# A change to a kernel

A Trainium2 kernel in raw Bass. Each change is traced through the code before it is run; then its result is given, and at the end why.

## The inputs

The reference program's inputs, by name, type and shape:

~~~text
x: float32 [64, 32, 128]
ctx_1024: float32 [64, 257, 128]
mask_BxS2_bk0: bool [64, 257]
L0_xattn_w_q: float32 [128, 128]
L0_xattn_w_kv: float32 [128, 256]
L0_xattn_w_proj: float32 [128, 128]
L0_xattn_w_rel: float32 [1, 16]
L0_attn_in_proj_w: float32 [512, 128]
L0_attn_dt_projs_weight: float32 [4, 256]
L0_attn_dt_projs_bias: float32 [4]
L0_attn_x_proj_w: float32 [2052, 256]
L0_attn_A: float32 [4, 128, 2]
L0_attn_D: float32 [4]
L0_attn_norm_B_w: float32 [256]
L0_attn_norm_C_w: float32 [256]
L0_attn_out_proj_w: float32 [128, 256]
L0_ffn_ln_gamma: float32 [128]
L0_ffn_ln_beta: float32 [128]
L0_ffn_mu: float32 [128, 16, 16]
L0_ffn_scale: float32 [1]
L0_ffn_w1: float32 [16, 128, 32]
L0_ffn_b1: float32 [16, 32]
L0_ffn_w2: float32 [16, 32, 128]
L0_ffn_b2: float32 [16, 128]
L1_xattn_Wq: float32 [128, 128]
L1_xattn_bq: float32 [128]
L1_xattn_Wk: float32 [128, 128]
L1_xattn_bk: float32 [128]
L1_xattn_Wv: float32 [128, 128]
L1_xattn_bv: float32 [128]
L1_xattn_Wo: float32 [128, 128]
L1_xattn_bo: float32 [128]
L1_attn_w_q: float32 [16, 64, 128]
L1_attn_w_k: float32 [16, 64, 128]
L1_attn_w_v: float32 [16, 64, 128]
L1_attn_w_o: float32 [1024, 128]
L1_ffn_tile_sigs: float32 [8, 128]
L1_ffn_W: float32 [8, 128, 128]
L1_ffn_b: float32 [8, 128]
~~~

## The kernel

This version passes the check below. Parts that the changes do not touch are left out, as marked.

~~~python
from contextlib import ExitStack
import numpy as np
import concourse.bass as bass
from concourse import mybir
F32 = mybir.dt.float32
U8 = mybir.dt.uint8
ALU = mybir.AluOpType
ACT = mybir.ActivationFunctionType
AX = mybir.AxisListType
P = 128
D = 128
B, N, S = 64, 32, 257
NB = P // N
T = B // NB
# ... lines 15 to 20 left out
    def sb(self, name, shape, dt=F32):
        return self.stack.enter_context(self.nc.sbuf_tensor(name, shape, dt))
# ... lines 23 to 34 left out
def later(n, first=0):
    return not isinstance(n, int) or n > first
def bc(ap, shape):
    return ap.broadcast_to(shape)
# ... lines 39 to 56 left out
def cross_attention_weights(k, d, ident):
    G, HG = 4, 4
    w_kv, pack = k.sb("xa_wkv", [P, 2 * D]), k.sb("xa_pack", [P, 3 * D + B + 5 * G + S + G * HG])
    at = [0]
    def part(n):
# ... lines 62 to 64 left out
        part(n) for n in (B, D, D, HG, HG, G, S, G * HG, HG, NB, P))
    first = [(w_kv[:, :], d["xa_wkv"]), (pack[:, :], d["xa_pack"])]
    return (w_kv, last_t, w_q, w_p, head_mask, q_mask, w_rel, rel, own_head, own_row, own_b, rep), first
def cross_attention(nc, d, weights, xres, ident, mv, rstd, nmr):
    G, HG = 4, 4
# ... lines 70 to 73 left out
    NT = B
    V0 = S
    with ExitStack() as stack:
# ... lines 77 to 109 left out
        q_ready, kcol_ready, kv_mm, kv_ready, s_mm, s_ready = (
            sem(n) for n in ("q_ready", "kcol_ready", "kv_mm", "kv_ready", "s_mm", "s_ready"))
        exp_ready, rinv_ready, prob_ready, plast_ready, pt_mm, pt_ready, pv_mm = (
            sem(n) for n in ("exp_ready", "rinv_ready", "prob_ready", "plast_ready", "pt_mm", "pt_ready", "pv_mm"))
        plt_mm, plt_ready, pvs_ready, out_mm, res_ready, stats_ready, moments_ready, mv_ready = (
            sem(n) for n in ("plt_mm", "plt_ready", "pvs_ready", "out_mm", "res_ready",
                             "stats_ready", "moments_ready", "mv_ready"))
# ... lines 117 to 121 left out
        def ahead(t, j, b, by):
            b += by
            return t + b // NB, (j + b // NB) % 2, b % NB
        def inside(t, b):
            return not isinstance(t, int) or 0 <= NB * t + b < NT
        def pairs(eng, slot):
# ... lines 128 to 131 left out
                for j in range(2):
                    for b in range(NB):
                        slot(i, j, b)
# ... lines 135 to 142 stand in the diff
        def _(sp):
            for r in range(R):
                sp.dma_start(ctx_t[:, r, :], ctx_b[:, r, :]).then_inc(ctx_in[r], 16)
# ... lines 146 to 152 left out
        def _(pe):
            def keys_values(t, j, b):
# ... lines 155 to 166 left out
            def scores(t, j, b):
# ... lines 168 to 172 left out
                if later(n):
                    pe.wait_ge(s_ready, G * n)
# ... lines 175 to 179 left out
            def turn(t, j, b):
                n, r = NB * t + b, ring(j, b)
                pe.wait_ge(prob_ready, n + 1)
                if later(n):
                    pe.wait_ge(pt_ready, n)
                for c in range(C):
                    for g in range(G):
                        last = nc.tensor.transpose(t_ps[:, c, g * P:g * P + P],
                                                   prob[:, r, g, c * P:c * P + P], ident[:, :])
                last.then_inc(pt_mm, 1)
# ... lines 190 to 201 left out
            def turn_last(t, j):
                pe.wait_ge(plast_ready, t + 1)
                pe.sem_inc(pe_past, 1)
                cols = p_last[:, j, :, :, :, :].rearrange("p u b g h -> p (u b g h)")
                for m in range(4):
                    last = nc.tensor.matmul(plt_ps[quarters(m), :], cols[:, quarters(m)], rep, start=True, stop=True)
                last.then_inc(plt_mm, 1)
            def project(t, i):
                pe.wait_ge(pvs_ready, HG * t + HG)
                pe.wait_ge(wv_ready, i + 1)
                pe.wait_ge(plt_ready, t + 1)
# ... lines 213 to 223 left out
                last.then_inc(xnt_mm, 1)
            def queries(q):
                pe.wait_ge(xnt_ready, q + 1)
# ... lines 227 to 255 stand in the diff
            last.then_inc(klast_mm, 1)
            keys_values(0, 0, 0)
            pe.wait_ge(id_in, 16)
# ... lines 259 to 262 left out
            keys_values(0, 0, 1)
# ... lines 264 to 270 left out
            scores(0, 0, 0)
            queries(1)
            turn_rows(2)
            keys_values(0, 0, 2)
            scores(0, 0, 1)
            queries(2)
            turn_rows(3)
# ... lines 278 to 283 stand in the diff
        def _(act):
            nc.scalar.preload_act_table(ACT.Sqrt)
            def roots(q):
# ... lines 287 to 295 left out
                if q >= 2:
                    act.wait_ge(qt_mm, q - 1)
                nc.scalar.copy(xn_t[:, q % 2, :], t_ps[:, q % 2, :]).then_inc(xnt_ready, 1)
# ... lines 299 to 310 stand in the diff
                                         accum_out=rsum[:, r, g:g + 1]).then_inc(exp_ready, 1)
            def turn(t, j, b):
                n = NB * t + b
                act.wait_ge(pt_mm, n + 1)
                if later(n, 1):
                    act.wait_ge(pv_mm, n - 1)
                nc.scalar.copy(p_t[:, b % 2, :, :], t_ps[:, :, :]).then_inc(pt_ready, 1)
# ... lines 318 to 326 stand in the diff
            act.wait_ge(klast_mm, 1)
            nc.scalar.copy(kv_last[:, :, :].rearrange("p a b -> p (a b)"), pv_ps[:, 0:2 * B]).then_inc(klast_ready, 1)
# ... lines 329 to 336 left out
            exps(0, 0, 0)
            queries(1)
            rows(2)
            exps(0, 0, 1)
# ... lines 341 to 346 left out
        def _(dve):
# ... lines 348 to 368 left out
            def copy_keys_values(t, j, b):
                n, r = NB * t + b, ring(j, b)
                dve.wait_ge(kv_mm, n + 1)
                if later(n, 7):
                    dve.wait_ge(pv_mm, n - 7)
                nc.vector.tensor_copy(kvs[:, r, :].rearrange("p (a s) -> p a s", a=2)[:, :, 0:SP_],
                                      kv_ps[:, :].rearrange("p (a s) -> p a s", a=2)).then_inc(kv_ready, 1)
            def scores(t, j, b):
                n, r = NB * t + b, ring(j, b)
                if later(n, 3):
                    dve.wait_ge(exp_ready, G * (n - 3))
                dve.wait_ge(s_mm, n + 1)
                dve.sem_inc(dve_past, 1)
                for g in range(G):
                    nc.vector.tensor_tensor_reduce(out=s_sb[:, b, g, :], in0=s_ps[:, g, 0:S], in1=nbias[:, g, :],
                                                   scale=1.0, scalar=3e38, op0=ALU.add, op1=ALU.min,
                                                   accum_out=nmax[:, r, g:g + 1]).then_inc(s_ready, 1)
# ... lines 386 to 399 left out
            def spread_last(t):
                dve.wait_ge(plt_mm, t + 1)
                if later(t):
                    dve.wait_ge(out_mm, t)
                nc.vector.tensor_tensor(pl_blk[:, :, :], plt_ps.rearrange("p (b q) -> p b q", b=NB),
                                        bc(own_b.rearrange("p (b o) -> p b o", o=1), (P, NB, N)), ALU.mult).then_inc(plt_ready, 1)
            def residual(t):
                dve.wait_ge(out_mm, t + 1)
                nc.vector.tensor_tensor(tile_at(xres, t), tile_at(xres, t), out_ps, ALU.add).then_inc(res_ready, 1)
            def output_stats(t):
                dve.wait_ge(res_ready, t + 1)
                dve.sem_inc(dve_past, 1)
                nc.vector.bn_stats(stats[:, :], tile_at(xres, t)).then_inc(stats_ready, 1)
            def output_moments(t):
                dve.wait_ge(stats_ready, t + 1)
                if later(t):
                    dve.wait_ge(mv_ready, t)
                dve.sem_inc(dve_past, 1)
                nc.vector.bn_aggr(moments[:, :], stats[:, :]).then_inc(moments_ready, 1)
            def keep_moments(t):
                dve.wait_ge(moments_ready, t + 1)
                nc.vector.tensor_copy(tile_at(mv, t), moments[:, :]).then_inc(mv_ready, 1)
# ... lines 422 to 445 stand in the diff
            dve.wait_ge(w_in, W_IN)
            for g in range(G):
                nc.vector.tensor_scalar(nbias[:, g, :], rel, w_rel[:, g:g + 1], None, ALU.mult).then_inc(nbias_ready, 1)
            input_stats(2)
            copy_keys_values(0, 0, 0)
            normalise(1)
            input_stats(3)
            copy_keys_values(0, 0, 1)
            dve.wait_ge(nbias_ready, G)
            scores(0, 0, 0)
            normalise(2)
            copy_keys_values(0, 0, 2)
# ... lines 458 to 465 stand in the diff
            keep_moments(T - 1)
        @block.gpsimd
        def _(pool):
            def scale(t, j, b):
                n, r = NB * t + b, ring(j, b)
                pool.wait_ge(rinv_ready, n + 1)
                nc.gpsimd.tensor_tensor(prob[:, r, :, :], prob[:, r, :, :],
                                        bc(rinv[:, r, :].rearrange("p (g o) -> p g o", o=1), (P, G, S)),
                                        ALU.mult).then_inc(prob_ready, 1)
            def last_column(t, j):
# ... lines 476 to 479 left out
                nc.gpsimd.tensor_tensor(p_last[:, j, j, :, :, :], bc(prob[:, NB * j:NB * j + NB, :, SP_:S], (P, NB, G, HG)),
                                        bc(own_row.rearrange("p (o u h) -> p o u h", o=1, u=1), (P, NB, G, HG)),
# ... lines 482 to 487 left out
            def queries(t, j):
                nc.gpsimd.tensor_tensor(q_blk[:, NB * j:NB * j + NB, :, :],
                                        bc(tile_at(q_all, t).rearrange("p (b o q) -> p b o q", b=NB, o=1), (P, NB, HG, N)),
                                        bc(q_mask.rearrange("p (o h u) -> p o h u", o=1, u=1), (P, NB, HG, N)),
# ... lines 492 to 496 left out
            def slot(i, j, b):
                t = i * 2 + j
                if inside(t, b + 1):
# ... lines 500 to 506 stand in the diff
                    queries(t + 2, j)
            pool.wait_ge(w_in, W_IN)
# ... lines 509 to 511 left out
            nc.gpsimd.tensor_tensor(v_last_x[:, :, :], bc(kv_last[:, 1, :].rearrange("p (b o) -> p b o", o=1), (P, B, G * HG)),
                                    bc(own_head.rearrange("p (o h) -> p o h", o=1), (P, B, G * HG)), ALU.mult).then_inc(vlx_ready, 1)
# ... lines 514 to 522 left out
def state_space_weights(k, d):
    H = 4
    w_in, w_x, w_out = k.sb("ss_win", [P, 4 * P]), k.sb("ss_wx", [P, 2, 2, 2, H, P]), k.sb("ss_wout", [P, 2, D])
    w_dt = k.sb("ss_wdt", [P, 2, 2 * H])
    dt_bias = k.sb("ss_dtb", [P, H])
    a_in, nb, ncw, d_col = k.sb("ss_a", [P, H, 2]), k.sb("ss_nb", [P, 2]), k.sb("ss_nc", [P, 2]), k.sb("ss_d", [P, 2])
    loads = [(w_in[:, :], d["ss_win"]), (w_x[:, :, :, :, :, :], d["ss_wx"]), (w_out[:, :, :], d["ss_wout"]),
             (w_dt[:, :, 0:H], d["ss_wdt"]), (w_dt[:, :, H:2 * H], d["ss_ind"]),
             (dt_bias[:, :], d["ss_dtb"].broadcast_to((P, H))), (a_in[:, :, :], d["ss_a"]),
             (nb[:, :], d["ss_nb"]), (ncw[:, :], d["ss_nc"]), (d_col[:, :], d["ss_d"])]
    return (w_in, w_x, w_out, w_dt, dt_bias, a_in, nb, ncw, d_col), loads
def state_space(nc, d, weights, xres, ident, mv, rstd, nmr):
    H, SUB, Q = 4, 2, 512
    CH = 2
    CT = T // CH
# ... lines 538 to 544 stand in the diff
        sem = lambda name: k.sem("ss_" + name)
        (w_in, w_x, w_out, w_dt, dt_bias, a_in, nb, ncw, d_col), w_ld, W_LD = weights
        a_sq, a_abs, a_m2r, a_2i = k.sb("ss_asq", [P, H, 2]), k.sb("ss_aabs", [P, H]), k.sb("ss_am2r", [P, H]), k.sb("ss_a2i", [P, H])
        ones, eps6, one = k.sb("ss_ones", [P, P]), k.sb("ss_eps", [P, 1]), k.sb("ss_one", [P, 1])
        xs, sz = k.sb("ss_xs", [P, 2, CN]), k.sb("ss_sz", [P, 2, CN])
        a_r, a_i = k.sb("ss_ar", [P, H, CN]), k.sb("ss_ai", [P, 2, H, CN])
        w, v, c_pl = k.sb("ss_w", [P, 2, H, CN]), k.sb("ss_v", [P, 2, H, CN]), k.sb("ss_c", [P, 2, H, CN])
# ... lines 552 to 558 stand in the diff
        def part(n):
            at[0] += n
            return room[:, at[0] - n:at[0]]
        xn = [part(P) for _ in range(2)]
        xnt = part(CN)
        m_b, d_b, r_b = ([part(Q) for _ in range(2)] for _ in range(3))
        dg_t, dg_s = ([part(Q).rearrange("p (t n) -> p t n", t=TS) for _ in range(2)] for _ in range(2))
        ss_b = [part(Q) for _ in range(SUB)]
        bank = [k.ps(f"ss_bank{i}", [P, Q]) for i in range(8)]
# ... lines 568 to 582 stand in the diff
        block = stack.enter_context(nc.Block())
        def span(s):
            return slice(s * Q, s * Q + Q)
        def steps(plane):
            dims = "r h" if len(plane.shape) == 4 else "h"
            return plane.rearrange(f"p {dims} (b l) -> p {dims} b l", l=N)
        @block.tensor
        def _(pe):
            pe.wait_ge(set_ready, 7)
            with pe.Fori(0, CH) as c:
# ... lines 593 to 596 left out
                for s in range(SUB):
                    pe.wait_ge(xnt_ready, SUB * c + s + 1)
                    for j in range(4):
# ... lines 600 to 602 left out
                        nc.tensor.matmul(bank[2 + n % 4][:, :], w_in[:, j * P:j * P + P], xnt[:, span(s)],
# ... lines 604 to 645 left out
                for s in range(SUB):
                    pe.wait_ge(ssb_ready, SUB * c + s + 1)
# ... lines 648 to 650 left out
                for u in range(U):
# ... lines 652 to 654 left out
                    if u >= 4:
                        pe.wait_ge(w_ready, U * c + u - 3)
# ... lines 657 to 659 left out
                    last.then_inc(sbc_mm, 1)
                def c_square_sums(u):
                    s, h = units[u]
                    for r in range(2):
                        pe.wait_ge(c_ready, 4 * (U * c + u) + 2 * r + 1)
                        last = nc.tensor.matmul(bank[4 + 2 * s + h // 2][64 * (h % 2):64 * (h % 2) + 64, :], ones[:, 0:64],
                                                sq[:, r, :], start=(r == 0), stop=(r == 1))
                    last.then_inc(ssc_mm, 1)
                pe.wait_ge(w_ready, U * (c + 1))
                pe.wait_ge(a_i_ready, U * (c + 1))
                for u, (s, h) in enumerate(units):
                    if u >= 2:
                        pe.wait_ge(c_ready, 4 * (U * c + u - 1))
                    for r in range(2):
                        for kb in range(2):
                            last = nc.tensor.matmul(bank[2 * (u % 2) + r][:, :], w_x[:, kb, 1, r, h, :], xs[:, kb, span(s)],
                                                    start=(kb == 0), stop=(kb == 1))
                        last.then_inc(c_mm, 1)
                    if u >= 1:
                        c_square_sums(u - 1)
                c_square_sums(U - 1)
# ... lines 681 to 690 stand in the diff
                        last.then_inc(y_mm, 1)
                for s in range(SUB):
                    pe.wait_ge(y_ready, 2 * SUB * c + 2 * s + 2)
                    pe.wait_ge(rc_ready, 4 * (c + 1))
# ... lines 695 to 698 left out
                    last.then_inc(o_mm, 1)
        @block.scalar
        def _(act):
# ... lines 702 to 705 left out
            with act.Fori(0, CH) as c:
                nc.scalar.preload_act_table(ACT.Silu)
                act.wait_ge(chunk_done, c + 1)
                for s in range(SUB):
                    act.wait_ge(xnt_mm, CT * c + TS * s + TS)
                    nc.scalar.copy(xnt[:, span(s)], bank[s][:, :]).then_inc(xnt_ready, 1)
                for s in range(SUB):
                    for j in range(4):
                        act.wait_ge(in_mm, U * c + 4 * s + j + 1)
                        nc.scalar.activation((xs if j < 2 else sz)[:, j % 2, span(s)], bank[2 + j][:, :],
# ... lines 716 to 733 left out
                for u, (s, h) in enumerate(units):
# ... lines 735 to 742 left out
                    else:
                        for sub in range(SUB):
                            act.wait_ge(ssb_mm, U * c + H * sub + H)
# ... lines 746 to 750 left out
                    if u >= 1:
                        s1, h1 = units[u - 1]
                        act.wait_ge(a_i_ready, U * c + u)
                        nc.scalar.mul(a_i[:, 0, h1, span(s1)], a_i[:, 1, h1, span(s1)], -1.0).then_inc(a_n_ready, 1)
                for s in range(SUB):
                    act.wait_ge(sst_mm, SUB * c + s + 1)
# ... lines 757 to 761 left out
                nc.scalar.mul(a_i[:, 0, H - 1, span(SUB - 1)], a_i[:, 1, H - 1, span(SUB - 1)], -1.0).then_inc(a_n_ready, 1)
                act.wait_ge(sc_ready, c + 1)
                for u in range(1, U, 2):
                    s, h = units[u]
                    if u >= 2:
                        act.wait_ge(sbc_mm, U * c + u - 1)
# ... lines 768 to 770 left out
                act.wait_ge(sbc_mm, U * (c + 1))
                act.wait_ge(a_r_ready, U * (c + 1))
                for u, (s, h) in enumerate(units):
                    j = u % 2
                    for r in range(2):
                        act.wait_ge(c_mm, 2 * (U * c + u) + r + 1)
                        if u >= 1:
                            act.wait_ge(ssc_mm, U * c + u)
                        nc.scalar.activation(sq[:, r, :], bank[2 * j + r][:, :], ACT.Square).then_inc(c_ready, 1)
                        nc.scalar.activation(c_pl[:, r, h, span(s)], bank[2 * j + r][:, :], ACT.Copy,
                                             scale=ncw[:, r:r + 1]).then_inc(c_ready, 1)
                for q in range(4):
                    act.wait_ge(ssc_mm, U * c + 2 * q + 2)
                    nc.scalar.activation(rc[:, q, :], bank[4 + q][:, :], ACT.Ln, bias=eps6[:, :], scale=1.0 / (2 * P)).then_inc(rc_ready, 1)
                act.wait_ge(rc_ready, 4 * (c + 1))
                for q in range(4):
                    last = nc.scalar.activation(rc[:, q, :], rc[:, q, :], ACT.Exp, scale=-0.5)
                last.then_inc(yr_ready, 1)
            nc.scalar.preload_act_table(ACT.Sqrt)
        @block.vector
        def _(dve):
# ... lines 792 to 804 left out
            with dve.Fori(0, CH) as c:
# ... lines 806 to 816 left out
                nc.vector.tensor_copy(tx[:, :, :], small[:, :, H:2 * H]).then_inc(x1_ready, 1)
# ... lines 818 to 827 left out
                def decay(u):
# ... lines 829 to 832 left out
                    nc.vector.scalar_tensor_tensor(r_b[j], d_b[j], 2.0, r_b[j], ALU.subtract, ALU.mult, reverse0=True).then_inc(r_ready, 1)
                    dve.wait_ge(r_ready, U * c + u + 1)
                    nc.vector.scalar_tensor_tensor(a_r[:, h, span(s)], m_b[j], 1.0, r_b[j], ALU.subtract, ALU.mult, reverse0=True).then_inc(a_r_ready, 1)
                    nc.vector.scalar_tensor_tensor(a_i[:, 1, h, span(s)], bank[6 + j][:, :], a_2i[:, h:h + 1], r_b[j],
# ... lines 837 to 841 left out
                dve.wait_ge(rbx_ready, c + 1)
                nc.vector.tensor_tensor(sc[:, :, :], tx[:, :, :], rb[:, :, :], ALU.mult).then_inc(sc_ready, 1)
# ... lines 844 to 855 stand in the diff
                                            bc(bank[u % 4][:, :].rearrange("p (o n) -> p o n", o=1), (P, 2, Q)), ALU.mult).then_inc(w_ready, 1)
                    if u >= 1:
                        next_sum(u - 1)
                next_sum(U - 1)
                dve.wait_ge(a_n_ready, U * (c + 1))
                dve.wait_ge(v_ready, 4 * VH * (c + 1))
                half = [slice(0, CB // 2), slice(CB // 2, CB)]
                chain = (va, vb)
                ws, vs, ar_s, ai_s = steps(w[:, :, :, :]), steps(v[:, :, :, :]), steps(a_r[:, :, :]), steps(a_i[:, :, :, :])
                def col(ap, q, at):
                    ap = ap[:, :, 0:VH, half[q], at] if len(ap.shape) == 5 else ap[:, 0:VH, half[q], at]
                    return ap if isinstance(at, int) else ap.squeeze(len(ap.shape) - 1)
                def step(l, g_plane, g_at, at):
                    base = 4 * N * c + 4 * l
                    for q in range(2):
                        if g_plane is vs:
                            dve.wait_ge(chain[q], base)
                        g = col(g_plane, q, g_at)
                        nc.vector.tensor_tensor(t1v[:, q], bc(col(ar_s, q, at).unsqueeze(1), (P, 2, VH, CB // 2)),
                                                g, ALU.mult).then_inc(chain[q], 1)
                        nc.vector.tensor_tensor(t2v[:, q], col(ai_s, q, at), g[:, ::-1], ALU.mult).then_inc(chain[q], 1)
                    for q in range(2):
                        dve.wait_ge(chain[q], base + 1)
                        nc.vector.tensor_tensor(col(vs, q, at), col(vs, q, at), t1v[:, q], ALU.add).then_inc(chain[q], 1)
                    for q in range(2):
                        dve.wait_ge(chain[q], base + 3)
                        nc.vector.tensor_tensor(col(vs, q, at), col(vs, q, at), t2v[:, q], ALU.add).then_inc(chain[q], 1)
                step(0, ws, 0, 0)
# ... lines 884 to 906 stand in the diff
                    for pair in range(2):
                        q = 2 * s + pair
                        dve.wait_ge(y_mm, U * c + 2 * q + 2)
                        nc.vector.tensor_tensor(rc[:, q, :], bank[q][:, :], rc[:, q, :], ALU.mult).then_inc(yr_done, 1)
                    for pair in range(2):
                        q = 2 * s + pair
                        dve.wait_ge(yr_done, 4 * c + q + 1)
                        nc.vector.scalar_tensor_tensor(xs[:, pair, span(s)], rc[:, q, :], d_col[:, pair:pair + 1],
                                                       sz[:, pair, span(s)], ALU.add, ALU.mult).then_inc(y_ready, 1)
                for s in range(SUB):
                    dve.wait_ge(o_mm, SUB * c + s + 1)
                    rows = xres[:, bass.ds(c * CT + s * TS, TS), :]
                    nc.vector.tensor_tensor(rows, rows, bank[4 + s][:, :].rearrange("p (t n) -> p t n", t=TS), ALU.add).then_inc(res_ready, 1)
                for i in range(CT):
                    dve.wait_ge(res_ready, SUB * c + i // TS + 1)
                    dve.sem_inc(dve_past, 1)
                    nc.vector.bn_stats(stats[:, i, :], tile_at(xres, c * CT + i)).then_inc(stats_ready, 1)
                for i in range(CT):
                    dve.wait_ge(stats_ready, CT * c + i + 1)
                    dve.sem_inc(dve_past, 1)
                    nc.vector.bn_aggr(moments[:, i, :], stats[:, i, :]).then_inc(moments_ready, 1)
                dve.wait_ge(moments_ready, CT * (c + 1))
                nc.vector.tensor_copy(mv[:, bass.ds(c * CT, CT), :], moments[:, :, :]).then_inc(chunk_done, 1)
        @block.gpsimd
        def _(pool):
            pool.wait_ge(w_ld, W_LD)
            with pool.Fori(0, CH) as c:
                pool.wait_ge(chunk_done, c + 1)
                def diagonals(dst, src, u, done, mm):
# ... lines 936 to 938 left out
                    nc.gpsimd.tensor_tensor(dst[u % 2], bc(ident[:, :].rearrange("p (o n) -> p o n", o=1), (P, TS, P)),
                                            bc(src[:, TS * s:TS * s + TS, h:h + 1], (P, TS, P)), ALU.mult).then_inc(done, 1)
# ... lines 941 to 943 left out
                for q in range(4):
                    s, pair = q // 2, q % 2
                    if q == 0:
                        pool.wait_ge(in_ready, U * (c + 1))
                    nc.gpsimd.tensor_tensor(sz[:, pair, span(s)], sz[:, pair, span(s)], xs[:, pair, span(s)], ALU.mult).then_inc(sz_ready, 1)
# ... lines 949 to 980 stand in the diff
             (beta[:, :], d["mo_beta"].broadcast_to((P, D))), (scale[:, :], d["mo_scale"].broadcast_to((P, 1)))]
    return (mu, gamma, beta, scale), loads
def expert_layers_weights(k, d):
    E, HID, G, C = 16, 32, 4, 2
# ... lines 985 to 998 left out
def expert_scores(nc, weights, joining, joined, xres, ident, mv, rstd, nmr, x1, disp, comb_t, ones):
    C, SLOTS = 2, 256
    with ExitStack() as stack:
# ... lines 1002 to 1028 left out
        HG = 4
        m_mm, m_ready, w_mm, w_ready = (sem(n) for n in ("m_mm", "m_ready", "w_mm", "w_ready"))
# ... lines 1031 to 1033 left out
        def _(pe):
# ... lines 1035 to 1038 left out
            for q in range(4):
# ... lines 1040 to 1045 left out
                if q >= 2:
                    pe.wait_ge(w_ready, q - 1)
# ... lines 1048 to 1067 left out
            def turn(t, j):
# ... lines 1069 to 1082 left out
            pe.wait_ge(w_ready, 4)
# ... lines 1084 to 1086 left out
            def slot(t, j):
                if not isinstance(t, int) or t + 2 < T:
                    turn_x(t + 2, j)
                turn(t, j)
                if not isinstance(t, int) or t + 2 < T:
                    logits(t + 2, j)
            slots(pe, slot)
        @block.scalar
        def _(act):
# ... lines 1096 to 1120 left out
            def exps(t, j):
                act.wait_ge(mx_ready, t + 1)
                if later(t, 1):
                    act.wait_ge(ct_mm, t - 1)
                nc.scalar.activation(comb[:, j, :], l_ps[:, j, 0:SLOTS], ACT.Exp, bias=mx[:, j:j + 1],
                                     accum_out=sm[:, j:j + 1]).then_inc(exp_ready, 1)
                act.wait_ge(sub_ready, t + 1)
                nc.scalar.activation(disp_t[:, j, :], disp_t[:, j, :], ACT.Exp).then_inc(expt_ready, 1)
# ... lines 1129 to 1138 left out
            def slot(t, j):
                if not isinstance(t, int) or t + 2 < T:
                    xut(t + 2, j)
                if not isinstance(t, int) or t + 1 < T:
                    exps(t + 1, 1 - j)
                out(t, j)
            slots(act, slot)
        @block.vector
        def _(dve):
# ... lines 1148 to 1164 left out
            for q in range(4):
                four = x1[:, 4 * q:4 * q + 4, :]
                dve.wait_ge(x1_ready, q + 1)
                nc.vector.tensor_tensor(four, four, bc(gamma[:, :].unsqueeze(1), (P, 4, D)), ALU.mult).then_inc(xg_ready, 1)
            for q in range(4):
                four = x1[:, 4 * q:4 * q + 4, :]
                dve.wait_ge(xg_ready, q + 1)
                nc.vector.tensor_tensor(four, four, bc(beta[:, :].unsqueeze(1), (P, 4, D)), ALU.add).then_inc(xn_ready, 1)
# ... lines 1173 to 1178 left out
            for q in range(4):
                dve.wait_ge(w_mm, q + 1)
                nc.vector.tensor_copy(w_vo[:, :, q, :], lt_ps[:, q % 2, :].rearrange("p (h c) -> p h c", h=HG)).then_inc(w_ready, 1)
# ... lines 1182 to 1192 left out
            def maxima(t, j):
# ... lines 1194 to 1203 left out
                nc.vector.tensor_tensor(disp_t[:, j, :].rearrange("p (e n) -> p e n", n=N), lt,
                                        bc(mxt[:, j, :].unsqueeze(2), (P, C * NB, N)), ALU.subtract).then_inc(sub_ready, 1)
            def scales(t, j):
# ... lines 1207 to 1211 left out
                part = disp_t[:, j, :].rearrange("p (e n) -> p e n", n=N)
                nc.vector.tensor_reduce(smt[:, j, :], part, AX.X, ALU.add).then_inc(smt_ready, 1)
# ... lines 1214 to 1222 left out
            def slot(t, j):
                if not isinstance(t, int) or t + 1 < T:
                    maxima(t + 1, 1 - j)
                if not isinstance(t, int) or t + 3 < T:
                    unit(t + 3, 1 - j)
                if not isinstance(t, int) or t + 1 < T:
                    scales(t + 1, 1 - j)
            slots(dve, slot)
        @block.gpsimd
        def _(pool):
            for t in range(T):
                nc.gpsimd.memset(disp[:, t, :], 0.0).then_inc(zero_ready, 1)
            def slot(t, j):
                pool.wait_ge(rst_ready, t + 1)
                part = disp_t[:, j, :].rearrange("p (e n) -> p e n", n=N)
                nc.gpsimd.tensor_tensor(part, part, bc(rst[:, j, :].unsqueeze(2), (P, C * NB, N)), ALU.mult).then_inc(dt_ready, 1)
            slots(pool, slot)
def slots(eng, slot, last=4):
# ... lines 1241 to 1247 left out
def expert_layers(nc, d, weights, ctx, xres, mv, xn, disp, comb_t):
    E, SL, HID, C = 16, 16, 32, 2
    G, EG = 4, 4
    with ExitStack() as stack:
# ... lines 1252 to 1262 left out
        (zero_ready, xs_ready, cs_ready, in_mm, in_ready, h_mm, pre_ready, h_ready, so_mm, so_ready, out_mm,
         res_ready, st_ready, mo_ready, past_v, past_g) = (sem(n) for n in (
# ... lines 1265 to 1273 left out
        def _(pe):
# ... lines 1275 to 1290 left out
            def combine(t, j):
                pe.wait_ge(so_ready, 2 * t + 2)
                pe.wait_ge(cs_ready, t + 1)
                if later(t):
                    pe.wait_ge(res_ready, t)
# ... lines 1296 to 1303 left out
            def second(t):
                for q in range(2):
                    pe.wait_ge(h_ready, EG * (t + 1))
# ... lines 1307 to 1314 left out
            def slot(t, j):
                hidden(t)
                if not isinstance(t, int) or t + 1 < T:
                    gather(t + 1, 1 - j)
                if later(t):
                    combine(t - 1, 1 - j)
                second(t)
# ... lines 1322 to 1327 left out
        def _(act):
# ... lines 1329 to 1334 left out
            def hidden(t):
# ... lines 1336 to 1338 left out
                for e in range(EG):
                    rows = slice(HID * e, HID * e + HID)
                    nc.scalar.activation(h_blk[rows, :, :, e, :], pre[rows, :, :, :], ACT.Gelu).then_inc(h_ready, 1)
# ... lines 1342 to 1350 left out
        def _(dve):
# ... lines 1352 to 1356 left out
            def bias(t):
                dve.wait_ge(h_mm, t + 1)
                if later(t):
                    dve.wait_ge(h_ready, EG * t)
# ... lines 1361 to 1369 left out
            def residual(t):
                dve.wait_ge(out_mm, t + 1)
                nc.vector.tensor_tensor(tile_at(xres, t), tile_at(xres, t), out_ps[:, 0:D], ALU.add).then_inc(res_ready, 1)
                statistics(nc, dve, t, xres, mv, stats, moments, res_ready, st_ready, mo_ready, past_v)
# ... lines 1374 to 1376 left out
            def slot(t, j):
                bias(t)
                if not isinstance(t, int) or t + 2 < T:
                    stage(t + 2, j)
                if later(t):
                    residual(t - 1)
                slots_out(t)
# ... lines 1384 to 1422 left out
def masked_attention(nc, d, weights, xres, ident, mv, rstd, nmr):
    KEYS, C = S - 1, (S - 1) // P
    NORM = -float(D) ** -0.5
    TP, U = 2, T // 2
    with ExitStack() as stack:
# ... lines 1428 to 1456 left out
        def steps(eng, slot, last=2):
            slot(0, 0)
            slot(1, 1)
            with eng.Fori(1, (U - last) // 2) as i:
                for j in range(2):
                    slot(i * 2 + j, j)
            for u in range(U - last, U):
                slot(u, u % 2)
# ... lines 1465 to 1478 left out
        def _(pe):
# ... lines 1480 to 1497 left out
            def scores(u, j):
                pe.wait_ge(qk_ready, u + 1)
                pe.wait_ge(ctxt_in[j], nth(u, j) * (LD // 2))
                for i in range(TP):
                    if later(u):
                        pe.wait_ge(skeep_ready, TP * (u - 1) + i + 1)
                    for b in range(NB):
                        last = nc.tensor.matmul(s_ps[N * b:N * b + N, i, 0:S], qk_t[:, i, N * b:N * b + N],
                                                ctx_t[:, j, i * NB + b, :], start=True, stop=True)
                    last.then_inc(s_mm, 1)
# ... lines 1508 to 1516 left out
            def turn_last(u, j):
                pe.wait_ge(plast_ready, u + 1)
                if later(u):
                    pe.wait_ge(plt_ready, u)
                if later(u, 1):
                    pe.wait_ge(res_ready, u - 1)
                for i in range(TP):
                    last = nc.tensor.transpose(l_ps[0:NB, i * P:i * P + P], p_last[:, j, i, :], ident[:, :])
                last.then_inc(plt_mm, 1)
# ... lines 1526 to 1583 left out
        def _(act):
# ... lines 1585 to 1599 left out
            def exps(u, j):
                if later(u, 1):
                    act.wait_ge(pt_mm, u - 1)
                    act.wait_ge(plast_ready, u - 1)
                    act.wait_ge(rinv_ready, u - 1)
                for i in range(TP):
                    act.wait_ge(sall_ready, TP * u + i + 1)
                    nc.scalar.activation(prob[:, j, i, :], s_all[:, j, i, :], ACT.Exp, bias=smin[:, j, i:i + 1], scale=-1.0,
                                         accum_out=rsum[:, j, i:i + 1]).then_inc(exp_ready, 1)
# ... lines 1609 to 1623 left out
            def slot(u, j):
                last_rows(u)
                if more(u):
                    queries(u + 2)
                    query_keys(u + 2)
                turn_c(u)
                values(u)
                if not isinstance(u, int) or u + 3 < U:
                    xnt(u + 3)
                if more(u):
                    exps(u + 2, j)
# ... lines 1635 to 1649 left out
        def _(dve):
# ... lines 1651 to 1657 left out
            def scores(u, j):
# ... lines 1659 to 1697 left out
            def residual(u):
                dve.wait_ge(out_mm, u + 1)
                nc.vector.tensor_tensor(xres[:, bass.ds(u * TP, TP), :], x_bo[:, bass.ds(u * TP, TP), :],
                                        l_ps[:, 0:TP * D].rearrange("p (i c) -> p i c", i=TP), ALU.add).then_inc(res_ready, 1)
# ... lines 1702 to 1744 left out
            def slot(u, j):
                last_column(u, j)
                if more(u):
                    masks_of(u + 2, j)
# ... lines 1749 to 1770 left out
def causal_attention(nc, d, weights, xres, ident, mv, rstd, nmr):
    H, G, HG = 16, 4, 4
    with ExitStack() as stack:
# ... lines 1774 to 1792 left out
        def _(pe):
# ... lines 1794 to 1812 left out
            def scores(t, j):
                pe.wait_ge(z_ready, G * t + G)
                if later(t):
                    pe.wait_ge(masked_ready, t)
                for b in range(NB):
                    last = nc.tensor.matmul(s_ps[N * b:N * b + N, :], xn_t[:, j, N * b:N * b + N], z[:, j, :, N * b:N * b + N],
                                            start=True, stop=True)
                last.then_inc(s_mm, 1)
# ... lines 1821 to 1861 left out
        def _(act):
# ... lines 1863 to 1875 left out
            def exps(t, j):
                act.wait_ge(sub_ready, t + 1)
                if later(t, 1):
                    act.wait_ge(pt_mm, t - 1)
                nc.scalar.activation(prob[:, j, :, :], s_sb[:, :, :], ACT.Exp).then_inc(exp_ready, 1)
# ... lines 1881 to 1885 left out
            def slot(t, j):
                exps(t, j)
                if not isinstance(t, int) or t + 1 < T:
                    turn_x(t + 1, 1 - j)
                    for g in range(G):
                        sources(t + 1, 1 - j, g)
                turn_p(t)
# ... lines 1893 to 1898 left out
        def _(dve):
# ... lines 1900 to 1904 left out
            def scores(t):
# ... lines 1906 to 1928 left out
            def residual(t):
                dve.wait_ge(out_mm, t + 1)
                nc.vector.tensor_tensor(tile_at(xres, t), tile_at(xres, t), o_ps[:, 0:D], ALU.add).then_inc(res_ready, 1)
                statistics(nc, dve, t, xres, mv, stats, moments, res_ready, st_ready, mo_ready, past_v)
# ... lines 1933 to 1956 left out
def routed_linear(nc, d, weights, xres, ident, mv, rstd, nmr):
    E, HALF = 8, 4
    STEPS = HALF + 1
    with ExitStack() as stack:
# ... lines 1961 to 1968 left out
        part = k.sb("rl_part", [P, 2, HALF + 1, D])
# ... lines 1970 to 2038 left out
            def slot(t, j):
                if not isinstance(t, int) or t + 2 < T:
                    stage(t + 2, j)
                parts(t, j)
# ... lines 2043 to 2086 left out
            def slot(t, j):
                add(t, j)
                if later(t):
                    finish(t - 1, 1 - j)
# ... lines 2091 to 2219 left out
~~~

## The check

Each version is built for the chip and then run in the instruction-level simulator with its race detector on. The run must end, and the outputs must be finite and agree with the reference within bounds. A version can fail by a data race, a semaphore race, a deadlock, NaN or inf, wrong values, a read of memory that it has not written, or a refusal by the build. The simulator fills memory that was never written with NaN and refuses most reads of bytes that still belong to an earlier tile.

## Change 1, to the kernel above

~~~diff
--- before.py
+++ after.py
@@ -135,8 +135,8 @@
             for j in range(2):
                 for b in range(NB):
                     slot(T // 2 - 1, j, b)
-            slot(T // 2, 0, 0)
-            slot(T // 2, 0, 1)
+            for b in range(3):
+                slot(T // 2, 0, b)
         def quarters(i):
             return slice(N * i, N * i + N)
         @block.sync
@@ -227,29 +227,30 @@
                 if q:
                     pe.wait_ge(qt_ready, q)
                 nc.tensor.matmul(pv_ps[:, :], w_q, xn_t[:, q % 2, :], start=True, stop=True).then_inc(qt_mm, 1)
+            def banks_read(t, b):
+                pe.wait_ge(s_ready, G * (NB * t + b + 4) if inside(t, b + 3) else G * NT)
             def slot(i, j, b):
                 t = i * 2 + j
-                n = NB * t + b
-                if inside(t, b + 4):
-                    keys_values(*ahead(t, j, b, 4))
+                if inside(t, b):
+                    turn(t, j, b)
                 if inside(t, b - 1):
                     values(*ahead(t, j, b, -1))
-                if b == 1 and later(t):
-                    pe.wait_ge(s_ready, G * n + 3 * G if inside(t, b + 2) else G * NT)
+                if inside(t, b + 5):
+                    keys_values(*ahead(t, j, b, 5))
+                if b == 0 and later(t):
+                    banks_read(t, b)
+                    if later(t, 1):
+                        pe.wait_ge(res_ready, t - 1)
+                    turn_last(t - 1, 1 - j)
+                if b == 2 and later(t):
+                    banks_read(t, b)
                     project(t - 1, i if j else i - 1)
-                if b == 3 and inside(t, b):
-                    pe.wait_ge(s_ready, G * n + 3 * G if inside(t, b + 2) else G * NT)
-                    if later(t):
+                if inside(t, b + 4):
+                    if b == 1 and later(t):
+                        pe.wait_ge(plt_ready, t)
+                    if b == 3 and later(t):
                         pe.wait_ge(res_ready, t)
-                    turn_last(t, j)
-                if inside(t, b):
-                    turn(t, j, b)
-                if inside(t, b + 3):
-                    if b == 0 and later(t):
-                        pe.wait_ge(plt_ready, t)
-                    if b == 2 and later(t):
-                        pe.wait_ge(res_ready, t)
-                    scores(*ahead(t, j, b, 3))
+                    scores(*ahead(t, j, b, 4))
             pe.wait_ge(w_in, W_IN)
             for i in range(2):
                 last = nc.tensor.matmul(pv_ps[:, i * B:i * B + B], w_kv[:, i * D:i * D + D], last_t, start=True, stop=True)
@@ -278,6 +279,8 @@
             keys_values(0, 0, 3)
             scores(0, 0, 2)
             queries(3)
+            keys_values(1, 1, 0)
+            scores(0, 0, 3)
             pe.wait_ge(qt_ready, NQ)
             pairs(pe, slot)
         @block.scalar
@@ -299,12 +302,12 @@
             def queries(q):
                 act.wait_ge(qt_mm, q + 1)
                 nc.scalar.copy(q_all[:, QT * q:QT * q + QT, :].rearrange("p t n -> p (t n)"), pv_ps[:, :]).then_inc(qt_ready, 1)
-            def exps(t, j, b):
+            def exps(t, j, b, groups=range(G)):
                 n, r = NB * t + b, ring(j, b)
                 if later(n, 7):
                     act.wait_ge(pt_mm, n - 7)
                     act.wait_ge(prob_ready, n - 7)
-                for g in range(G):
+                for g in groups:
                     act.wait_ge(s_ready, G * n + g + 1)
                     nc.scalar.activation(prob[:, r, g, :], s_sb[:, b, g, :], ACT.Exp,
                                          bias=nmax[:, r, g:g + 1], scale=-1.0,
@@ -318,9 +321,11 @@
             def slot(i, j, b):
                 t = i * 2 + j
                 if inside(t, b + 2):
-                    exps(*ahead(t, j, b, 2))
+                    exps(*ahead(t, j, b, 2), range(G // 2))
                 if inside(t, b):
                     turn(t, j, b)
+                if inside(t, b + 2):
+                    exps(*ahead(t, j, b, 2), range(G // 2, G))
             act.wait_ge(eps_set, 1)
             roots(0)
             roots(1)
@@ -422,24 +427,24 @@
             def slot(i, j, b):
                 t = i * 2 + j
                 before = later(t)
-                if inside(t, b + 4):
-                    copy_keys_values(*ahead(t, j, b, 4))
                 if inside(t, b + 1):
                     inverse(*ahead(t, j, b, 1))
                 if b == 0 and before:
                     gather_values(t - 1)
+                if inside(t, b + 5):
+                    copy_keys_values(*ahead(t, j, b, 5))
+                if b == 0 and later(t, 1):
+                    output_moments(t - 2)
+                if inside(t, b + 4):
+                    scores(*ahead(t, j, b, 4))
+                if b == 0 and before:
+                    spread_last(t - 1)
+                if b == 1 and later(t, 1):
+                    keep_moments(t - 2)
+                if b == 2 and before:
+                    residual(t - 1)
                 if b == 3 and before:
-                    output_moments(t - 1)
-                if inside(t, b + 3):
-                    scores(*ahead(t, j, b, 3))
-                if b == 1 and before:
-                    residual(t - 1)
-                if b == 2 and before:
                     output_stats(t - 1)
-                if b == 3:
-                    spread_last(t)
-                if b == 3 and before:
-                    keep_moments(t - 1)
             input_stats(0)
             input_stats(1)
             normalise(0)
@@ -458,8 +463,10 @@
             scores(0, 0, 1)
             normalise(3)
             copy_keys_values(0, 0, 3)
+            scores(0, 0, 2)
             inverse(0, 0, 0)
-            scores(0, 0, 2)
+            copy_keys_values(1, 1, 0)
+            scores(0, 0, 3)
             pairs(dve, slot)
             output_stats(T - 1)
             output_moments(T - 1)
@@ -500,7 +507,7 @@
                     scale(*ahead(t, j, b, 1))
                 if b == 0 and j == 1:
                     last_weights(i)
-                if b == 2:
+                if b == 2 and inside(t, b):
                     last_column(t, j)
                 if b == 3 and inside(t + 2, 0):
                     last_keys(t + 2, j)
@@ -538,7 +545,7 @@
     CB, CN = B // CH, B * N // CH
     TS = CT // SUB
     U = SUB * H
-    VH = H - 1
+    VH = H
     units = [(s, h) for s in range(SUB) for h in range(H)]
     with ExitStack() as stack:
         k = Scope(nc, stack)
@@ -552,7 +559,6 @@
         sq, rc = k.sb("ss_sq", [P, 2, Q]), k.sb("ss_rc", [P, 4, Q])
         x1, dta, dt, tau, tx, rb, sc = (k.sb("ss_" + n, [P, CT, H]) for n in ("x1", "dta", "dt", "tau", "tx", "rb", "sc"))
         t1v, t2v = k.sb("ss_t1v", [P, 2, 2, VH, CB // 2]), k.sb("ss_t2v", [P, 2, 2, VH, CB // 2])
-        t1p, t2p = k.sb("ss_t1p", [P, 2, CB]), k.sb("ss_t2p", [P, 2, CB])
         stats, moments = k.sb("ss_stats", [P, CT, 6]), k.sb("ss_moments", [P, CT, 2])
         room = c_pl[:, :, :, :].rearrange("p r h n -> p (r h n)")
         at = [0]
@@ -568,15 +574,15 @@
         (a_sq_ready, a_sum_ready, set_ready, chunk_done, xn_ready, xnt_mm, xnt_ready, in_mm, in_ready,
          small_mm, x1_ready, soft_ready, dt_ready, tau_ready, dgt_ready, tau_mm, m_ready, d1_ready, r0_ready,
          rt_ready, r_ready, a_r_ready, a_i_ready, a_n_ready, b_mm, b_ready, ssb_mm, ssb_ready, sst_mm, rb_ready, rbx_ready,
-         sc_ready, sbc_mm, w_ready, v_ready, c_mm, c_ready, ssc_mm, rc_ready, sz_ready, va, vb, gp, pv_ready, h_ready,
-         hp_ready, prod_ready, prodp_ready, y_mm, yr_ready, yr_done, y_ready, o_mm, res_ready, stats_ready, moments_ready,
+         sc_ready, sbc_mm, w_ready, v_ready, c_mm, c_ready, ssc_mm, rc_ready, sz_ready, va, vb, h_ready,
+         prod_ready, y_mm, yr_ready, yr_done, y_ready, o_mm, res_ready, stats_ready, moments_ready,
          dve_past) = (sem(n) for n in (
             "a_sq_ready", "a_sum_ready", "set_ready", "chunk_done", "xn_ready", "xnt_mm",
             "xnt_ready", "in_mm", "in_ready", "small_mm", "x1_ready", "soft_ready", "dt_ready", "tau_ready", "dgt_ready",
             "tau_mm", "m_ready", "d1_ready", "r0_ready", "rt_ready", "r_ready", "a_r_ready", "a_i_ready",
             "a_n_ready", "b_mm", "b_ready", "ssb_mm", "ssb_ready", "sst_mm", "rb_ready", "rbx_ready", "sc_ready",
-            "sbc_mm", "w_ready", "v_ready", "c_mm", "c_ready", "ssc_mm", "rc_ready", "sz_ready", "va", "vb", "gp",
-            "pv_ready", "h_ready", "hp_ready", "prod_ready", "prodp_ready", "y_mm", "yr_ready", "yr_done", "y_ready", "o_mm",
+            "sbc_mm", "w_ready", "v_ready", "c_mm", "c_ready", "ssc_mm", "rc_ready", "sz_ready", "va", "vb",
+            "h_ready", "prod_ready", "y_mm", "yr_ready", "yr_done", "y_ready", "o_mm",
             "res_ready", "stats_ready", "moments_ready", "dve_past"))
         dgs_ready = sem("dgs_ready_even"), sem("dgs_ready_odd")
         norm = NormScales(k, "ss", mv, rstd, nmr)
@@ -681,10 +687,7 @@
                 pe.wait_ge(c_ready, 4 * U * (c + 1))
                 for s in range(SUB):
                     for h in range(H):
-                        if h < VH:
-                            pe.wait_ge(prod_ready, SUB * VH * c + VH * s + h + 1)
-                        else:
-                            pe.wait_ge(prodp_ready, SUB * c + s + 1)
+                        pe.wait_ge(prod_ready, U * c + VH * s + h + 1)
                         for r in range(2):
                             last = nc.tensor.matmul(bank[2 * s + h // 2][64 * (h % 2):64 * (h % 2) + 64, :], ones[:, 0:64],
                                                     c_pl[:, r, h, span(s)], start=(r == 0), stop=(r == 1))
@@ -844,12 +847,11 @@
                 decay(U - 1)
                 def next_sum(u):
                     s, h = units[u]
-                    if h < VH:
-                        dve.wait_ge(w_ready, U * c + u + 1)
-                        bs = slice(s * (CB // 2), (s + 1) * (CB // 2))
-                        ws, vs = steps(w[:, :, :, :])[:, :, h, bs, :], steps(v[:, :, :, :])[:, :, h, bs, :]
-                        nc.vector.tensor_tensor(vs[:, :, :, 0:N - 1], ws[:, :, :, 0:N - 1], ws[:, :, :, 1:N], ALU.add).then_inc(v_ready, 1)
-                        nc.vector.tensor_copy(vs[:, :, :, N - 1], ws[:, :, :, N - 1]).then_inc(v_ready, 1)
+                    dve.wait_ge(w_ready, U * c + u + 1)
+                    bs = slice(s * (CB // 2), (s + 1) * (CB // 2))
+                    ws, vs = steps(w[:, :, :, :])[:, :, h, bs, :], steps(v[:, :, :, :])[:, :, h, bs, :]
+                    nc.vector.tensor_tensor(vs[:, :, :, 0:N - 1], ws[:, :, :, 0:N - 1], ws[:, :, :, 1:N], ALU.add).then_inc(v_ready, 1)
+                    nc.vector.tensor_copy(vs[:, :, :, N - 1], ws[:, :, :, N - 1]).then_inc(v_ready, 1)
                 for u, (s, h) in enumerate(units):
                     dve.wait_ge(sbc_mm, U * c + u + 1)
                     nc.vector.tensor_tensor(w[:, :, h, span(s)], w[:, :, h, span(s)],
@@ -884,23 +886,18 @@
                 for l in range(1, N):
                     step(l, vs, l - 1, l)
                 for u, (s, h) in enumerate(units):
-                    if h < VH:
-                        if u == 0:
-                            for q in range(2):
-                                dve.wait_ge(chain[q], 4 * N * (c + 1))
-                        bs = slice(s * (CB // 2), (s + 1) * (CB // 2))
-                        wu, vu = ws[:, :, h, bs, :], vs[:, :, h, bs, :]
-                        nc.vector.tensor_tensor(vu[:, :, :, 0:N - 1], vu[:, :, :, 0:N - 1], wu[:, :, :, 1:N], ALU.subtract).then_inc(h_ready, 1)
+                    if u == 0:
+                        for q in range(2):
+                            dve.wait_ge(chain[q], 4 * N * (c + 1))
+                    bs = slice(s * (CB // 2), (s + 1) * (CB // 2))
+                    wu, vu = ws[:, :, h, bs, :], vs[:, :, h, bs, :]
+                    nc.vector.tensor_tensor(vu[:, :, :, 0:N - 1], vu[:, :, :, 0:N - 1], wu[:, :, :, 1:N], ALU.subtract).then_inc(h_ready, 1)
                 n = 0
                 dve.wait_ge(c_ready, 4 * U * (c + 1))
                 for u, (s, h) in enumerate(units):
-                    if h < VH:
-                        n += 1
-                        dve.wait_ge(h_ready, SUB * VH * c + n)
-                        nc.vector.tensor_tensor(c_pl[:, :, h, span(s)], c_pl[:, :, h, span(s)], v[:, :, h, span(s)], ALU.mult).then_inc(prod_ready, 1)
-                for s in range(SUB):
-                    dve.wait_ge(hp_ready, SUB * c + s + 1)
-                    nc.vector.tensor_tensor(c_pl[:, :, VH, span(s)], c_pl[:, :, VH, span(s)], v[:, :, VH, span(s)], ALU.mult).then_inc(prodp_ready, 1)
+                    n += 1
+                    dve.wait_ge(h_ready, SUB * VH * c + n)
+                    nc.vector.tensor_tensor(c_pl[:, :, h, span(s)], c_pl[:, :, h, span(s)], v[:, :, h, span(s)], ALU.mult).then_inc(prod_ready, 1)
                 dve.wait_ge(yr_ready, c + 1)
                 dve.wait_ge(sz_ready, 4 * (c + 1))
                 for s in range(SUB):
@@ -949,32 +946,6 @@
                 pool.wait_ge(sc_ready, c + 1)
                 for u in range(0, U, 2):
                     diagonals(dg_s, sc, u, dgs_ready[0], sbc_mm)
-                ws, vs, ar_s, ai_s = (steps(x) for x in (w[:, :, :, :], v[:, :, :, :], a_r[:, :, :], a_i[:, :, :, :]))
-                wh, vh, arh, aih = ws[:, :, VH, :, :], vs[:, :, VH, :, :], ar_s[:, VH, :, :], ai_s[:, :, VH, :, :]
-                part = [slice(s * (CB // 2), (s + 1) * (CB // 2)) for s in range(SUB)]
-                for s in range(SUB):
-                    pool.wait_ge(w_ready, U * c + H * s + H)
-                    vp, wp = vh[:, :, part[s], :], wh[:, :, part[s], :]
-                    nc.gpsimd.tensor_tensor(vp[:, :, :, 0:N - 1], wp[:, :, :, 0:N - 1], wp[:, :, :, 1:N], ALU.add).then_inc(pv_ready, 1)
-                    nc.gpsimd.tensor_copy(vp[:, :, :, N - 1], wp[:, :, :, N - 1]).then_inc(pv_ready, 1)
-                pool.wait_ge(a_n_ready, U * (c + 1))
-                pool.wait_ge(pv_ready, 4 * (c + 1))
-                def step(l, g):
-                    base, at = 4 * N * c + 4 * l, vh[:, :, :, l]
-                    if l > 0:
-                        pool.wait_ge(gp, base)
-                    nc.gpsimd.tensor_tensor(t1p[:, :, :], bc(arh[:, :, l].unsqueeze(1), (P, 2, CB)), g, ALU.mult).then_inc(gp, 1)
-                    nc.gpsimd.tensor_tensor(t2p[:, :, :], aih[:, :, :, l], g[:, ::-1], ALU.mult).then_inc(gp, 1)
-                    pool.wait_ge(gp, base + 1)
-                    nc.gpsimd.tensor_tensor(at, at, t1p[:, :, :], ALU.add).then_inc(gp, 1)
-                    pool.wait_ge(gp, base + 3)
-                    nc.gpsimd.tensor_tensor(at, at, t2p[:, :, :], ALU.add).then_inc(gp, 1)
-                for l in range(N):
-                    step(l, vh[:, :, :, l - 1] if l else wh[:, :, :, 0])
-                pool.wait_ge(gp, 4 * N * (c + 1))
-                for s in range(SUB):
-                    vp, wp = vh[:, :, part[s], :], wh[:, :, part[s], :]
-                    nc.gpsimd.tensor_tensor(vp[:, :, :, 0:N - 1], vp[:, :, :, 0:N - 1], wp[:, :, :, 1:N], ALU.subtract).then_inc(hp_ready, 1)
 def expert_scores_weights(k, d):
     mu, gamma, beta, scale = k.sb("mo_mu", [P, 256]), k.sb("mo_gamma", [P, D]), k.sb("mo_beta", [P, D]), k.sb("mo_scale", [P, 1])
     loads = [(mu[:, :], d["mo_mu"]), (gamma[:, :], d["mo_gamma"].broadcast_to((P, D))),
~~~

### Trace

1. Hunks in order.
 - `pairs` tail: one more slot, (T//2, 0, 2).
 - PE slot: order becomes turn, values, keys_values at +5, `turn_last(t-1)` at b 0, `project(t-1)` at b 2, scores at +4; `banks_read` is new. Touches t_ps, kv_ps, s_ps, plt_ps, out_ps and s_ready, plt_ready, res_ready.
 - PE and DVE prologues: item 4's keys and item 3's scores are added.
 - ACT `exps`: split in two around `turn`.
 - DVE slot: reordered, with stats one or two slots later.
 - Pool: `last_column` guarded by `inside`.
 - state_space: VH becomes 4, Pool's head 3 branch and its four semaphores go, t1v/t2v grow, and prod_ready/v_ready/h_ready counts change.

2. Indices. T=16, NB=4, NT=64. `ahead(t,j,3,5)` gives b=8, so t+2, same j, b 0. `ahead(t,j,0,-1)` gives t-1, other j, b 3. For integer t, PE slot m runs turn(m), values(m-1), keys(m+5) and scores(m+4). Keys 0..4 and scores 0..3 are in the prologue, so slot 0 starts at 5 and 4, with no gap or repeat. At slot 59 scores(63) is the last, and slot 58 has keys(63). Slot (16,0) does values(63).

3. Tail coverage. At t=16, b 0 runs gather_values(15), output_moments(14) and spread_last(15). b 1 runs keep_moments(14) and b 2 residual(15). The three trailing calls do tile 15. Output_stats(14) ran at (15,3). PE runs turn_last(15) at (16,0) and project(15) at (16,2). Pool at (16,2) would have run last_column(16), but `b == 2 and inside(t, b)` stops it.

4. Prologue: can it jam? PE: kv3, scores2, queries3, kv4, scores3. DVE: copy3, scores2, inverse0, copy4, scores3. PE scores3 needs s_ready 12, given by DVE scores2, which stands before inverse0. Inverse0 needs exps 0, which need only scores0. Copy4 needs kv_mm 5, after queries(3). That needs ACT's rows and queries, and nothing later from DVE than normalise(3), which stands before copy3. No cycle.

5. s_ps shared with plt_ps and out_ps? Their allocation is not printed; the waits suggest sharing, so suppose the worst. At (t,0), `banks_read` waits for G*(4t+4): DVE has read scores up to 4t+3, the last PE issued. Then come turn_last(t-1) and scores(4t+4). DVE runs scores(4t+4), waiting s_mm 4t+5, before spread_last(t-1), so the plt read starts after that PE write. PE's next write, scores(4t+5) at b 1, stands behind `pe.wait_ge(plt_ready, t)`, and spread_last(t-1) raises it to t.

6. The same for out_ps. At (t,2) `banks_read` asks G*(4t+6), and the last issued is scores(4t+5). Project(t-1) and scores(4t+6) follow. DVE residual(t-1) comes after DVE scores(4t+6), and PE scores(4t+7) waits res_ready t. Last trips: (15,0) has inside(15,3), so G*64. At (15,2) and (16,0) the value is G*NT=256, which scores(63) reaches. Turn_last(15) also waits res_ready 15, from residual(14) at DVE (15,2). The PSUM rule on two engines in one bank is met.

7. Steady-state deadlock at slot m. PE turn(m) wants prob_ready m+1, Pool slot m-1, from inverse(m) in DVE slot m-1, from exps(m) in ACT slot m-2, from scores(m) in slot m-4. Values(m-1) wants ACT's turn of slot m-1. Keys(m+5) presumably wants copy(m+4), DVE slot m-1. DVE gather_values(t-1) at (t,0) wants values(4t-1), which PE issues in slot 4t before anything needing that DVE slot. DVE spread_last(t-1) wants turn_last in the same PE slot. turn_last(t-1) wants plast_ready t, Pool slot 4t-2, already behind the scale(4t) that turn(4t) awaited. Every edge points backward or forward in one slot.

8. Could exps(4t+8) overwrite prob while Pool's last_column(t) still reads it? Apart from s_ready, `exps` itself waits only pt_mm and prob_ready. The old code ordered this through spread_last at b 3, which has moved. Now scores(4t+8) is PE slot 4t+4, and turn_last(t) stands ahead of it with `pe.wait_ge(plast_ready, t + 1)`. Then s_mm, s_ready and exps follow. For t=0: turn_last(0) at slot 4, scores(8) at slot 4 afterwards. Ordered.

9. Ring reuse. DVE scores(n) overwrites s_sb[b] of n-4 after exp_ready G*(n-3), exactly the four groups of n-4. Splitting ACT's exps keeps their order, so the count holds. Copy(n) waits pv_mm n-7, values(n-8). ACT turn(n) waits pv_mm n-1, values(n-2), which frees p_t of that parity.

10. Stats: output_stats(t) at (t+1,3) rewrites stats after keep_moments(t-1) at (t+1,1) waited moments_ready t. Moments are guarded by `mv_ready`. pvs rewritten by gather_values(t-1) comes after residual(t-2), which waited out_mm t-1.

11. last_weights(i) on Pool at (2i+1,0) against project(2i-1), now at PE (2i,2). Scores(8i+5), which feed Pool's scale there, are now issued before that project, so an implicit order is gone. Whether a wait on out_mm guards its buffer is in lines left out. project's wv_ready i+1 itself is met: tile 2i at slot (2i+1,2), and tile 2i-1 with i-1.

12. state_space counts. next_sum gives 2 incs for 8 units, 16 per chunk, and the wait is 4*4*(c+1)=16(c+1). h_ready gives 8 per chunk, waited 8c+n. prod_ready gives 8, waited 8c+4s+h+1, up to 16 in chunk 1. y_mm is still one per unit. The chain gets 4 per step per q, base 128c+4l. The semaphore tuple and names drop the same four entries in the same places.

13. Pool's removed waits: w_ready, a_n_ready, pv_ready, gp. DVE's `next_sum` waits w_ready per unit, and step waits a_n_ready U(c+1) and v_ready. Does a_r of unit 7 have a wait? It is written before a_i[1] of that unit on the FIFO VectorE; the ACT copy behind a_n_ready 8(c+1) comes after that a_i. The removed Pool step read the same bytes by this path. t1v reuse in the next chunk follows `dve.wait_ge(chain[q], 4 * N * (c + 1))`.

14. Shapes and space. col gives [P,2,4,16], t1v[:, q] the same; dims r,h,b as before with h 3 to 4. t1v and t2v grow by 2*2*1*16*4=256 bytes each; t1p and t2p freed 2*32*4=256 bytes each. Net zero. Head 3's mult has the operands of the other heads, all SBUF.

15. Forecast: no fault follows from the printed lines. The riskiest new ordering is prob overwritten ahead of last_column, closed by plast_ready in turn_last ahead of scores(4t+8). The remaining doubt is step 11's unseen guard. A pass is expected.

Verdict before the run: it passes the check (chance of passing: 82 in 100).

### Result

The version passed the check. It also gave the right result on a Trainium2 chip.

## Why change 1 passed

A near version deadlocked:

~~~text
DeadlockException: Deadlock detected!
simulate(): machine quiescent with 5 timeline(s) still parked — deadlock:
  The program has branches, so an instruction said to be still to come may never run.
  Core 0: PL is stuck at I-2734 (EventSemaphore, just before kernel.py:487): xa_prob_ready (Sem143) is 64 and must be >= 68. Everything found on this core that adds to it has run; PL I-2727 (TensorTensor, kernel.py:479) is the last in program order.
[cut]
~~~

From that version to this one:

~~~diff
--- before.py
+++ after.py
@@ -508,5 +508,5 @@
                 if b == 0 and j == 1:
                     last_weights(i)
-                if b == 2:
+                if b == 2 and inside(t, b):
                     last_column(t, j)
                 if b == 3 and inside(t + 2, 0):
~~~

The easiest place to break is the extra tail slot. `pairs` now ends with `for b in range(3): slot(T // 2, 0, b)`, so Pool too enters slot b = 2 with t = 16, although the tiles end at t = 15 and only NT = 64 items exist. DVE and PE need that slot for `residual(t - 1)` and `project(t - 1, ...)`. Pool has nothing to do there. `if b == 2 and inside(t, b):` computes 4·16 + 2 = 66, not below 64, and skips `last_column`.

The near version differs only in testing `b == 2` alone. It ran `last_column(16, 0)`. Its wait is not printed, but the message fits it: Pool is stuck with xa_prob_ready at 64 and needing 68, which is 4·16 + 4. `prob_ready` rises once per `scale`, and `scale` runs only for items 0 to 63, so 64 is its final value. The message agrees: everything found that adds to it has run. The other four parked timelines likely wait for Pool further on. In the kernel before the change, the tail stopped at b = 1, so this call was never reached for t = 16.

The rule comes from the code and the message: a wait must not ask for more increments than the program makes.

The trace in hindsight. The forecast was right. Step 3 decided it: it names the Pool call at (16,2) and the guard that stops it, though without the count 64 against 68.

Step 11 is false in "so an implicit order is gone". DVE runs `residual(2i-1)`, which waits `out_mm` 2i, in slot 8i+2, before `inverse(8i+5)` in slot 8i+4. Pool's `scale(8i+5)` waits `rinv_ready` 8i+6 ahead of `last_weights(i)`, so project(2i-1) still comes first. That closes the doubt step 15 kept.

Step 7 rested on left-out waits for keys_values and gather_values, and step 5 on a supposed bank sharing. The pass shows no deadlock or race there in this run.

To carry over. When a shared slot loop gets an extra tail slot for some engines, check on every other engine that each call at that slot is guarded by the item range, and compare its wait with the total number of increments.
